# A change to a kernel

A Trainium2 kernel in Tile for eight cores. Each change is traced through the code before it is run; then its result is given, and at the end why.

## The inputs

From the reference program:

~~~python
kernel_name = 'mk_adaln_d1_jaxref_r8_09cd5b'
_drawn_inputs = setup_float32
def setup_float32(seed: int=0):
    np.random.seed(seed)
    _w = jnp.asarray
    def _L0_attn_setup():
        import jax, jax.numpy as jnp
        import numpy as np
        D = 128
        key = jax.random.key(0)
        ks = jax.random.split(key, 7)
        s = 1.0 / np.sqrt(D)
        return {'x': jax.random.normal(ks[0], (4, 256, D), dtype=jnp.float32), 'Wq': jax.random.uniform(ks[1], (D, D), jnp.float32, -s, s), 'bq': jax.random.uniform(ks[2], (D,), jnp.float32, -s, s), 'Wk': jax.random.uniform(ks[3], (D, D), jnp.float32, -s, s), 'bk': jax.random.uniform(ks[4], (D,), jnp.float32, -s, s), 'Wv': jax.random.uniform(ks[5], (D, D), jnp.float32, -s, s), 'bv': jax.random.uniform(ks[6], (D,), jnp.float32, -s, s)}
    _L0_attn_in = _L0_attn_setup()
    def _L0_ffn_setup():
        import jax, jax.numpy as jnp
        import numpy as np
        EMBED_DIM = 128
        HIDDEN_DIM = 512
        NUM_EXPERTS = 8
        TOP_K = 2
        key = jax.random.key(0)
        ks = jax.random.split(key, 4)
        std1 = float(np.sqrt(2.0 / EMBED_DIM))
        std2 = float(np.sqrt(2.0 / HIDDEN_DIM))
        x = jax.random.normal(ks[0], (1, 256, EMBED_DIM), dtype=jnp.float32)
        w_router = jax.random.normal(ks[1], (EMBED_DIM, NUM_EXPERTS), dtype=jnp.float32) * 0.02
        w1 = jax.random.normal(ks[2], (NUM_EXPERTS, EMBED_DIM, HIDDEN_DIM), dtype=jnp.float32) * std1
        b1 = jnp.zeros((NUM_EXPERTS, HIDDEN_DIM), dtype=jnp.float32)
        w2 = jax.random.normal(ks[3], (NUM_EXPERTS, HIDDEN_DIM, EMBED_DIM), dtype=jnp.float32) * std2
        b2 = jnp.zeros((NUM_EXPERTS, EMBED_DIM), dtype=jnp.float32)
        return {'x': x, 'w_router': w_router, 'w1': w1, 'b1': b1, 'w2': w2, 'b2': b2}
    _L0_ffn_in = _L0_ffn_setup()
    _L0_c = _w((lambda *s: np.random.randn(*s).astype(np.float32) * 0.05)(4, 128))
    _L0_wmod = _w((lambda *s: np.random.randn(*s).astype(np.float32) * 0.05)(128, 6 * 128) * 128 ** (-0.5))
    _d = {'L0_attn_x': _L0_attn_in['x'], 'L0_attn_Wq': _L0_attn_in['Wq'], 'L0_attn_bq': _L0_attn_in['bq'], 'L0_attn_Wk': _L0_attn_in['Wk'], 'L0_attn_bk': _L0_attn_in['bk'], 'L0_attn_Wv': _L0_attn_in['Wv'], 'L0_attn_bv': _L0_attn_in['bv'], 'L0_ffn_w_router': _L0_ffn_in['w_router'], 'L0_ffn_w1': _L0_ffn_in['w1'], 'L0_ffn_b1': _L0_ffn_in['b1'], 'L0_ffn_w2': _L0_ffn_in['w2'], 'L0_ffn_b2': _L0_ffn_in['b2'], 'L0_c': _L0_c, 'L0_wmod': _L0_wmod}
    _x0 = _d['L0_attn_x']
    _d['L0_attn_x'] = jax.random.normal(jax.random.fold_in(jax.random.key(0), 1), (4, 1024, 128), dtype=_x0.dtype)
    del _x0
    return _d
def setup_float32(seed=0):
    import zlib
    import numpy as np
    out = dict(_drawn_inputs(seed))
    spreads = {'L0_ffn_b1': (0.0, 0.8), 'L0_ffn_b2': (0.0, 0.8)}
    factors = {'L0_attn_bq': 3.924, 'L0_attn_bk': 8.0, 'L0_attn_bv': 3.66}
    for name, (base, spread) in spreads.items():
        noise = np.random.default_rng([zlib.crc32(name.encode()), seed]).standard_normal(out[name].shape)
        drawn = base * np.exp(spread * noise) if base else spread * noise
        out[name] = jnp.asarray(drawn.astype(out[name].dtype))
    for name, factor in factors.items():
        out[name] = (out[name] * factor).astype(out[name].dtype)
    return out
def setup_inputs():
    return {k: jnp.asarray(v).astype(jnp.bfloat16) for k, v in setup_float32(0).items()}
~~~

## The kernel

This version passes the check below.

~~~python
from contextlib import ExitStack
import concourse.bass as bass
from concourse import mybir
from concourse.libnrt import (
    PhysicalAddress,
    get_dma_mask_from_physical,
    logical_to_physical_core_id,
)
ACT = mybir.ActivationFunctionType
ALU = mybir.AluOpType
AX = mybir.AxisListType
BF16 = mybir.dt.bfloat16
F32 = mybir.dt.float32
U32 = mybir.dt.uint32
P = 128
D = 128
E = 8
H = 512
NC = 8
T = 4
ARMS = 256
PIECES = ((0, 2), (2, 2))
NT = 2 * T
def input_shard_spec():
    batch = ("core_a", "core_b")
    return {
        "L0_attn_x": (batch, None, None),
        "L0_c": (batch, None),
    }
def _send_plan(arm):
    rank = arm.logical % NC
    node = arm.node_id_4
    base = arm.logical - rank
    phys = [logical_to_physical_core_id(base + r, node, trn_type="TRN2") for r in range(NC)]
    masks = [get_dma_mask_from_physical(phys[r], phys[0]) for r in range(NC)]
    return rank, PhysicalAddress.from_phys(phys[0], node_id=node), masks
def kernel(tc, ins, outs):
    nc = tc.nc
    out = outs[0]
    x = ins["L0_attn_x"]
    ET = mybir.EngineType
    with ExitStack() as ctx:
        const = ctx.enter_context(tc.sbuf_pool(name="const", bufs=1))
        work = ctx.enter_context(tc.sbuf_pool(name="work", bufs=2))
        gpool = ctx.enter_context(tc.sbuf_pool(name="gpool", bufs=3))
        psT = ctx.enter_context(tc.psum_pool(name="psT", bufs=2))
        psM = ctx.enter_context(tc.psum_pool(name="psM", bufs=2))
        def big():
            return psS.tile([P, 1024], F32, name="big", tag="big")
        def stt(dtype=F32):
            return psT.tile([P, 512], dtype, name="stt", tag="stt")
        def mid(dtype=F32):
            return psM.tile([P, 512], dtype, name="mid", tag="mid")
        front = ExitStack()
        attn = ExitStack()
        ps1 = front.enter_context(tc.psum_pool(name="ps1", bufs=1))
        ps_t = [ps1.tile([P, 512], BF16, name=f"ps_t{g}", tag=f"t{g}") for g in range(3)]
        ps_x = mid()
        ps_g = ps1.tile([P, 512], F32, name="ps_g")
        every = [const.tile([P, NC, n * D], BF16, name=f"every{t0}") for t0, n in PIECES]
        for ev in every:
            nc.vector.memset(ev[:].bitcast(U32), 0)
        with tc.manual_schedule():
            junk = const.tile([P, 512], BF16, name="junk")
            nc.gpsimd.memset(junk[:], 0.5)
            ident = const.tile([P, P], BF16, name="ident")
            nc.gpsimd.memset(ident[:], 1.0)
            nc.gpsimd.affine_select(
                out=ident[:], in_=ident[:], compare_op=ALU.is_equal, fill=0.0, base=0,
                pattern=[[-1, P]], channel_multiplier=1,
            )
            epst = const.tile([P, 1], F32, name="epst")
            nc.gpsimd.memset(epst[:], 1e-5)
            one4 = const.tile([P, 4], F32, name="one4")
            nc.gpsimd.memset(one4[:, 0:4:2], 0.0)
            nc.gpsimd.memset(one4[:, 1:4:2], 1.0)
            ones = const.tile([P, P], BF16, name="ones")
            nc.gpsimd.memset(ones[:], 1.0)
            eidx = const.tile([P, E], F32, name="eidx")
            nc.gpsimd.iota(eidx[:], pattern=[[1, E]], base=0, channel_multiplier=0,
                           allow_small_or_imprecise_dtypes=True)
            mhalf = const.tile([P, 2], F32, name="mhalf")
            nc.gpsimd.memset(mhalf[:], -0.5)
            vt = const.tile([P, NT, D + 1], BF16, name="vt")
            nc.gpsimd.memset(vt[:, :, D : D + 1], 1.0)
        cc = ctx.enter_context(
            tc.collective(replica_groups=[list(range(NC))], shared_outs=[ev[:] for ev in every], sems=2)
        )
        recv = cc.sems
        with tc.manual_schedule():
            nc.scalar.preload_act_table_set("natural_log_exp_and_others")
            xs = const.tile([P, 2, T, D], BF16, name="xs")
            x_v = x.rearrange("b (h p j) d -> (b p) h j d", h=2, p=P, j=T)
            nc.sync.dma_start(out=xs[:, 0], in_=x_v[:, 0])
            nc.scalar.dma_start(out=xs[:, 1], in_=x_v[:, 1])
            ccol = const.tile([P, 1], BF16, name="ccol")
            nc.sync.dma_start(out=ccol[:], in_=ins["L0_c"].rearrange("b d -> d b"))
            wmod = const.tile([P, 6, D], BF16, name="wmod")
            nc.scalar.dma_start(out=wmod[:], in_=ins["L0_wmod"].rearrange("k (s d) -> k s d", s=6))
            wq = const.tile([P, D], BF16, name="wq")
            nc.sync.dma_start(out=wq[:], in_=ins["L0_attn_Wq"][:, :])
            wk = const.tile([P, D], BF16, name="wk")
            nc.scalar.dma_start(out=wk[:], in_=ins["L0_attn_Wk"][:, :])
            wv = const.tile([P, D], BF16, name="wv")
            nc.sync.dma_start(out=wv[:], in_=ins["L0_attn_Wv"][:, :])
            bq = const.tile([P, 1], BF16, name="bq")
            nc.sync.dma_start(out=bq[:], in_=ins["L0_attn_bq"].rearrange("(d o) -> d o", o=1))
            bvb = const.tile([P, D], BF16, name="bvb")
            nc.sync.dma_start(
                out=bvb[:], in_=ins["L0_attn_bv"].rearrange("(o d) -> o d", o=1).broadcast_to([P, D])
            )
            rank_sp = nc.sync.partition_id()
            half = rank_sp % 2
            half_pe = nc.tensor.partition_id() % 2
            xo = const.tile([P, T, D], BF16, name="xo")
            nc.sync.dma_start(
                out=xo[:],
                in_=x[:, bass.ds(half * (T * P), T * P), :].rearrange("b (p j) d -> (b p) j d", p=P),
            )
            w1 = const.tile([P, E, P, 4], BF16, name="w1")
            w2 = const.tile([P, E, 4, D], BF16, name="w2")
            wr = const.tile([P, E], BF16, name="wr")
            b1 = const.tile([P, E, 4], BF16, name="b1")
            b2 = const.tile([E, D], BF16, name="b2")
            for g in range(0, E, 2):
                nc.sync.dma_start(
                    out=w2[:, g : g + 2],
                    in_=ins["L0_ffn_w2"][g : g + 2].rearrange("e (p c) d -> p e c d", p=P),
                )
                if g == 0:
                    nc.sync.dma_start(out=b2[:], in_=ins["L0_ffn_b2"][:, :])
                    nc.sync.dma_start(out=wr[:], in_=ins["L0_ffn_w_router"][:, :])
                    nc.sync.dma_start(out=b1[:], in_=ins["L0_ffn_b1"].rearrange("e (p c) -> p e c", p=P))
                nc.sync.dma_start(
                    out=w1[:, g : g + 2],
                    in_=ins["L0_ffn_w1"][g : g + 2].rearrange("e d (p c) -> d e p c", p=P),
                )
            ce = const.tile([P, 1], F32, name="ce")
            nc.scalar.activation(out=ce[:], in_=ccol[:], func=ACT.Exp, scale=-1.0)
            xt = xs[:].rearrange("p h j d -> p (h j) d")
            st = const.tile([P, NT, 6], F32, name="st")
            mean = const.tile([P, NT], F32, name="mean")
            var = const.tile([P, NT], F32, name="var")
            dif = const.tile([P, NT], F32, name="dif")
            rstd = const.tile([P, NT], F32, name="rstd")
            lnv = const.tile([P, NT], F32, name="lnv")
            sc = const.tile([P, P], BF16, name="sc")
            def bn(t):
                nc.vector.bn_stats(out=st[:, t], in_=xt[:, t])
            def agg0(g):
                s = slice(g * 4, g * 4 + 4)
                nc.vector.tensor_tensor(out=dif[:, s], in0=st[:, s, 1], in1=st[:, s, 4], op=ALU.subtract)
                nc.vector.tensor_tensor(out=mean[:, s], in0=st[:, s, 1], in1=st[:, s, 4], op=ALU.add)
                nc.vector.tensor_tensor(out=var[:, s], in0=st[:, s, 2], in1=st[:, s, 5], op=ALU.add)
            def agg1(g):
                s = slice(g * 4, g * 4 + 4)
                nc.vector.scalar_tensor_tensor(
                    out=dif[:, s], in0=dif[:, s], scalar=32.0, in1=dif[:, s], op0=ALU.mult, op1=ALU.mult
                )
                nc.vector.tensor_scalar(
                    out=mean[:, s], in0=mean[:, s], scalar1=0.5, scalar2=None, op0=ALU.mult
                )
            def agg2(g):
                s = slice(g * 4, g * 4 + 4)
                nc.vector.tensor_tensor(out=var[:, s], in0=var[:, s], in1=dif[:, s], op=ALU.add)
                nc.scalar.activation(out=lnv[:, s], in_=var[:, s], func=ACT.Ln, scale=1.0 / D, bias=epst[:])
                nc.scalar.activation(out=rstd[:, s], in_=lnv[:, s], func=ACT.Exp, scale=-0.5)
            def warm(k, n=512, dst=None):
                dst = ps_x if dst is None else dst
                for _ in range(k):
                    nc.tensor.matmul(dst[:, 0:n], lhsT=junk[:, 0:P], rhs=junk[:, 0:n], start=True, stop=True)
            warm(6)
            ps_w = mid()
            nc.tensor.matmul(ps_w[:, 0:128], lhsT=wq[:], rhs=wk[:], start=True, stop=True)
            nc.tensor.matmul(ps_w[:, 128:129], lhsT=wk[:], rhs=bq[:], start=True, stop=True)
            mqk = const.tile([P, D], BF16, name="mqk")
            uq = const.tile([P, 1], F32, name="uq")
            ps_v = stt(BF16)
            nc.tensor.transpose(ps_v[:, 0:128], wv[:], ident[:])
            warm(2)
            for t in range(5):
                bn(t)
            agg0(0)
            bn(5)
            agg1(0)
            bn(6)
            agg2(0)
            nc.scalar.copy(out=mqk[:], in_=ps_w[:, 0:128])
            nc.scalar.copy(out=uq[:], in_=ps_w[:, 128:129])
            bn(7)
            nc.vector.tensor_scalar(out=ce[:], in0=ce[:], scalar1=1.0, scalar2=None, op0=ALU.add)
            agg0(1)
            nc.vector.reciprocal(out=ce[:], in_=ce[:])
            agg1(1)
            nc.vector.tensor_scalar(
                out=sc[:], in0=ccol[:].to_broadcast([P, P]), scalar1=ce[:], scalar2=None, op0=ALU.mult
            )
            agg2(1)
            ps_m = stt()
            for i, s in enumerate((0, 1, 3, 4)):
                nc.tensor.matmul(ps_m[:, i : i + 1], lhsT=wmod[:, s], rhs=sc[:, 0:1], start=True, stop=True)
            for i, s in enumerate((2, 5)):
                nc.tensor.matmul(ps_g[:, i * D : i * D + D], lhsT=sc[:], rhs=wmod[:, s], start=True, stop=True)
            modc = const.tile([P, 4], F32, name="modc")
            gsg = const.tile([P, 2, D], F32, name="gsg")
            gab = const.tile([P, 2, D], F32, name="gab")
            gate = const.tile([P, 2, D], F32, name="gate")
            def gate_op(i, step):
                raw = ps_g[:, i * D : i * D + D]
                if step == 0:
                    nc.vector.tensor_scalar(
                        out=gsg[:, i], in0=raw, scalar1=0.0, scalar2=-0.5, op0=ALU.is_ge, op1=ALU.add
                    )
                elif step == 1:
                    nc.vector.scalar_tensor_tensor(
                        out=gab[:, i], in0=raw, scalar=4.0, in1=gsg[:, i], op0=ALU.mult, op1=ALU.mult
                    )
                else:
                    nc.vector.scalar_tensor_tensor(
                        out=gate[:, i], in0=gab[:, i], scalar=0.5, in1=gsg[:, i], op0=ALU.max, op1=ALU.mult
                    )
            xn = const.tile([P, NT, D], BF16, name="xn")
            hT = const.tile([P, NT, P], BF16, name="hT")
            groups = ((0, 4), (4, 2), (6, 2))
            def xn_tile(t):
                nc.vector.tensor_scalar(
                    out=xn[:, t], in0=xt[:, t], scalar1=mean[:, t : t + 1], scalar2=rstd[:, t : t + 1],
                    op0=ALU.subtract, op1=ALU.mult,
                )
                g = 0 if t < 4 else (t - 4) // 2 + 1
                i = t - groups[g][0]
                nc.tensor.transpose(ps_t[g][:, i * P : (i + 1) * P], xn[:, t], ident[:])
            def modulate(g):
                t0, n = groups[g]
                dst = hT[:, t0 : t0 + n]
                src = ps_t[g][:, 0 : n * P].rearrange("p (j t) -> p j t", j=n)
                if g < 2:
                    nc.scalar.activation(
                        out=dst, in_=src, func=ACT.Identity, scale=modc[:, 1:2], bias=modc[:, 0:1]
                    )
                else:
                    nc.vector.tensor_scalar(
                        out=dst, in0=src, scalar1=modc[:, 1:2], scalar2=modc[:, 0:1], op0=ALU.mult, op1=ALU.add
                    )
            for t in range(8):
                xn_tile(t)
                if t == 1:
                    nc.vector.tensor_tensor(out=modc[:], in0=ps_m[:, 0:4], in1=one4[:], op=ALU.add)
                if t == 3:
                    modulate(0)
                if t == 5:
                    modulate(1)
                warm(1, 128)
            gate_op(0, 0)
            modulate(2)
            gate_op(0, 1)
            warm(2)
            gate_op(0, 2)
            xb = const.tile([P, T, D], F32, name="xb")
            gbv = const.tile([P, D], F32, name="gbv")
            nc.gpsimd.tensor_tensor(out=gbv[:], in0=bvb[:], in1=gate[:, 0], op=ALU.mult)
            for t in range(T):
                nc.gpsimd.tensor_tensor(out=xb[:, t], in0=xo[:, t], in1=gbv[:], op=ALU.add)
            hTf = hT[:].rearrange("p t q -> p (t q)")
            ps_q0, ps_q1 = mid(), mid()
            nc.tensor.matmul(ps_q0[:, 0:P], lhsT=mqk[:], rhs=hTf[:, bass.ds(half_pe * (T * P), P)],
                             start=True, stop=True)
            nc.tensor.matmul(ps_q1[:, 0 : 3 * P], lhsT=mqk[:], rhs=hTf[:, bass.ds(half_pe * (T * P) + P, 3 * P)],
                             start=True, stop=True)
            qT = const.tile([P, T * P], BF16, name="qT")
            nc.vector.tensor_scalar(
                out=qT[:, 0:P], in0=ps_q0[:, 0:P], scalar1=uq[:], scalar2=None, op0=ALU.add
            )
            wvT = const.tile([P, D], BF16, name="wvT")
            nc.vector.tensor_tensor(out=wvT[:], in0=ps_v[:, 0:128], in1=gate[:, 0], op=ALU.mult)
            nc.scalar.activation(out=qT[:, P:512], in_=ps_q1[:, 0 : 3 * P], func=ACT.Identity, bias=uq[:])
            for i in range(3):
                gate_op(1, i)
            gbb = const.tile([P, D], BF16, name="gbb")
            nc.gpsimd.tensor_copy(out=gbb[:], in_=gate[:, 1])
            b2g = const.tile([E, D], BF16, name="b2g")
            nc.gpsimd.tensor_tensor(out=b2g[:], in0=b2[:], in1=gbb[0:E, :], op=ALU.mult)
            w2g = const.tile([P, E, 4, D], BF16, name="w2g")
            def gate_w2(e):
                for c in range(4):
                    nc.gpsimd.tensor_tensor(out=w2g[:, e, c], in0=w2[:, e, c], in1=gbb[:], op=ALU.mult)
            for e in range(5):
                gate_w2(e)
            x1 = const.tile([P, T, D], F32, name="x1")
            h2T = const.tile([P, T, P], BF16, name="h2T")
            dgs, pTs, pso = {}, {}, {}
            s2 = const.tile([P, T, 6], F32, name="s2")
            mv = const.tile([P, T, 2], F32, name="mv")
            ve = const.tile([P, T], F32, name="ve")
            r2 = const.tile([P, T], F32, name="r2")
            rs = const.tile([P, T], F32, name="rs")
            nmx = const.tile([P, T], F32, name="nmx")
            def scores(t):
                ps_s = big()
                for g in range(2):
                    nc.tensor.matmul(
                        ps_s[:, g * 512 : (g + 1) * 512], lhsT=qT[:, t * P : (t + 1) * P],
                        rhs=hTf[:, g * 512 : (g + 1) * 512], start=True, stop=True,
                    )
                nc.vector.tensor_reduce(
                    out=nmx[:, t : t + 1], in_=ps_s[:], axis=AX.X, op=ALU.max, negate=True
                )
            def diag(t):
                dgs[t] = work.tile([P, P], BF16, name="dg", tag="dg")
                nc.scalar.activation(out=dgs[t][:], in_=ident[:], func=ACT.Identity, scale=nmx[:, t : t + 1])
            def scores_t(t, between=None):
                pT = work.tile([P, NT, P], BF16, name="pT", tag="pT")
                for g in range(2):
                    ps_st = stt()
                    for k in range(4):
                        o = ps_st[:, k * P : (k + 1) * P]
                        nc.tensor.matmul(o, lhsT=hT[:, g * 4 + k], rhs=qT[:, t * P : (t + 1) * P],
                                         start=True, stop=False)
                        nc.tensor.matmul(o, lhsT=ones[:], rhs=dgs[t][:], start=False, stop=True)
                    nc.scalar.activation(
                        out=pT[:, g * 4 : g * 4 + 4].rearrange("p t q -> p (t q)"), in_=ps_st[:], func=ACT.Exp
                    )
                    if g == 0 and between is not None:
                        diag(between)
                pTs[t] = pT
            def attend(t):
                ps_o = mid()
                for kt in range(NT):
                    nc.tensor.matmul(
                        ps_o[:, 0 : D + 1], lhsT=pTs[t][:, kt], rhs=vt[:, kt], start=(kt == 0), stop=(kt == NT - 1)
                    )
                pso[t] = ps_o
            def ln2(t, steps):
                c = slice(t, t + 1)
                for step in steps:
                    if step == "r":
                        nc.vector.reciprocal(out=rs[:, c], in_=pso[t][:, D : D + 1])
                    elif step == "x":
                        nc.vector.scalar_tensor_tensor(
                            out=x1[:, t], in0=pso[t][:, 0:D], scalar=rs[:, c], in1=xb[:, t],
                            op0=ALU.mult, op1=ALU.add,
                        )
                    elif step == "s":
                        nc.vector.bn_stats(out=s2[:, t], in_=x1[:, t])
                    elif step == "a":
                        nc.vector.bn_aggr(out=mv[:, t], in_=s2[:, t])
                    elif step == "v":
                        nc.vector.tensor_scalar(
                            out=ve[:, c], in0=mv[:, t, 1:2], scalar1=1e-5, scalar2=None, op0=ALU.add
                        )
                        nc.gpsimd.tensor_tensor(out=r2[:, c], in0=ve[:, c], in1=mhalf[:, 0:1], op=ALU.pow)
                    else:
                        xn2 = work.tile([P, D], BF16, name="xn2", tag="xn2")
                        nc.vector.tensor_scalar(
                            out=xn2[:], in0=x1[:, t], scalar1=mv[:, t, 0:1], scalar2=r2[:, c],
                            op0=ALU.subtract, op1=ALU.mult,
                        )
                        if t % 2 == 0:
                            ps_h[t // 2] = stt(BF16)
                        nc.tensor.transpose(
                            ps_h[t // 2][:, (t % 2) * P : (t % 2 + 1) * P], xn2[:], ident[:]
                        )
            ps_h = {}
            def ln2_out(g):
                nc.vector.tensor_scalar(
                    out=h2T[:, 2 * g : 2 * g + 2],
                    in0=ps_h[g][:, 0 : 2 * P].rearrange("p (t q) -> p t q", t=2),
                    scalar1=modc[:, 3:4], scalar2=modc[:, 2:3], op0=ALU.mult, op1=ALU.add,
                )
            front.close()
            psS = attn.enter_context(tc.psum_pool(name="psS", bufs=2, reuse_waits="tile"))
            scores(0)
            scores(1)
            ps_vv = [stt() for _ in range(2)]
            for t in range(NT):
                nc.tensor.matmul(ps_vv[t // 4][:, (t % 4) * P : (t % 4 + 1) * P], lhsT=hT[:, t], rhs=wvT[:],
                                 start=True, stop=True)
            diag(0)
            for g in range(2):
                nc.scalar.copy(
                    out=vt[:, g * 4 : g * 4 + 4, 0:D], in_=ps_vv[g][:].rearrange("p (t d) -> p t d", t=4)
                )
            scores(2)
            scores_t(0, between=1)
            scores(3)
            scores_t(1, between=2)
            attend(0)
            scores_t(2, between=3)
            attend(1)
            ln2(0, "rxsav")
            ln2(1, "rx")
            scores_t(3)
            nc.scalar.preload_act_table_set("gelu_apprx_tanh_and_others")
            ln2(0, "n")
            ln2(1, "sav")
            gate_w2(5)
            attend(2)
            attend(3)
            ln2(2, "rx")
            ln2(1, "n")
            ln2(2, "s")
            ln2_out(0)
            ln2(2, "av")
            ln2(3, "rxsav")
            for e in range(6, 8):
                gate_w2(e)
            mine = [const.tile([P, n, D], BF16, name=f"mine{t0}") for t0, n in PIECES]
            acc = const.tile([P, T, D], F32, name="acc")
            wt = const.tile([P, T, E], F32, name="wt")
            h2f = h2T[:].rearrange("p t q -> p (t q)")
            gts = {}
            def up_part(u, part):
                e, t0, n = u
                if u not in gts:
                    gts[u] = gpool.tile([P, 4, T * P], BF16, name="gt", tag="gt")
                w = n * P
                for i in range(2):
                    c = part * 2 + i
                    ps = psF.tile([P, 512], F32, name="up", tag="up")
                    nc.tensor.matmul(ps[:, 0:w], lhsT=w1[:, e, :, c],
                                     rhs=h2f[:, t0 * P : t0 * P + w], start=True, stop=True)
                    nc.scalar.activation(
                        out=gts[u][:, c, 0:w], in_=ps[:, 0:w], func=ACT.Gelu_apprx_tanh,
                        bias=b1[:, e, c : c + 1],
                    )
            ps2 = {}
            def down(u, ts):
                e, t0, n = u
                if u not in ps2:
                    ps2[u] = mid() if u == units[2] else stt()
                for t in ts:
                    for c in range(4):
                        nc.tensor.matmul(
                            ps2[u][:, t * P : (t + 1) * P], lhsT=gts[u][:, c, t * P : (t + 1) * P],
                            rhs=w2g[:, e, c], start=(c == 0), stop=(c == 3),
                        )
            def combine(u):
                e, t0, n = u
                for t in range(n):
                    tt = t0 + t
                    piece = 0 if tt < PIECES[1][0] else 1
                    nc.vector.scalar_tensor_tensor(
                        out=acc[:, tt] if e < E - 1 else mine[piece][:, tt - PIECES[piece][0]],
                        in0=ps2[u][:, t * P : (t + 1) * P], scalar=wt[:, tt, e : e + 1], in1=x1[:, tt] if e == 0 else acc[:, tt],
                        op0=ALU.mult, op1=ALU.add,
                    )
            units = [(0, 0, 2), (1, 0, 2), (0, 2, 2), (1, 2, 2)] + [(e, 0, 4) for e in range(2, 6)]
            units += [(e, t0, n) for t0, n in PIECES for e in (6, 7)]
            attn.close()
            psF = ctx.enter_context(tc.psum_pool(name="psF", bufs=4, reuse_waits="tile"))
            up_part(units[0], 0)
            up_part(units[0], 1)
            ln2(2, "n")
            warm(3, dst=stt())
            ln2(3, "n")
            ln2_out(1)
            ps_l = mid()
            up_part(units[1], 0)
            for t in range(T):
                nc.tensor.matmul(ps_l[:, t * E : (t + 1) * E], lhsT=h2T[:, t], rhs=wr[:], start=True, stop=True)
            up_part(units[1], 1)
            down(units[0], (0, 1))
            lg = const.tile([P, T, E], F32, name="lg")
            nc.vector.tensor_copy(out=lg[:], in_=ps_l[:, 0 : T * E].rearrange("p (t e) -> p t e", t=T))
            top = const.tile([P, T, E], F32, name="top")
            tix = const.tile([P, T, E], U32, name="tix")
            for t in range(T):
                nc.vector.max(out=top[:, t], in_=lg[:, t])
            ld = const.tile([P, T, E], F32, name="ld")
            nc.vector.tensor_tensor(
                out=ld[:], in0=lg[:], in1=top[:, :, 0:1].to_broadcast([P, T, E]), op=ALU.subtract
            )
            for t in range(T):
                nc.vector.max_index(out=tix[:, t], in_max=top[:, t], in_values=lg[:, t])
            th = const.tile([P, T, E], F32, name="th")
            nc.scalar.activation(out=th[:], in_=ld[:], func=ACT.Tanh, scale=0.5)
            tif = const.tile([P, T, 2], F32, name="tif")
            nc.vector.tensor_copy(out=tif[:], in_=tix[:, :, 0:2])
            den = const.tile([P, T, E], F32, name="den")
            nc.vector.tensor_scalar(out=den[:], in0=th[:], scalar1=-1.0, scalar2=1.0, op0=ALU.mult, op1=ALU.add)
            mk = const.tile([P, 2, T, E], F32, name="mk")
            eb = eidx[:].rearrange("p (o e) -> p o e", o=1).to_broadcast([P, T, E])
            for k in range(2):
                nc.vector.tensor_tensor(
                    out=mk[:, k], in0=eb, in1=tif[:, :, k : k + 1].to_broadcast([P, T, E]), op=ALU.is_equal
                )
            nc.vector.reciprocal(out=den[:], in_=den[:])
            nc.vector.tensor_tensor(out=mk[:, 0], in0=mk[:, 0], in1=mk[:, 1], op=ALU.add)
            pe = const.tile([P, T, E], F32, name="pe")
            nc.vector.scalar_tensor_tensor(out=pe[:], in0=th[:], scalar=1.0, in1=den[:], op0=ALU.add, op1=ALU.mult)
            sm = const.tile([P, T], F32, name="sm")
            nc.vector.tensor_reduce(out=sm[:], in_=pe[:], axis=AX.X, op=ALU.add)
            nc.vector.tensor_tensor(out=pe[:], in0=pe[:], in1=mk[:, 0], op=ALU.mult)
            nc.vector.reciprocal(out=sm[:], in_=sm[:])
            nc.vector.tensor_tensor(
                out=wt[:], in0=pe[:], in1=sm[:].rearrange("p (t o) -> p t o", o=1).to_broadcast([P, T, E]),
                op=ALU.mult,
            )
            wtb = const.tile([P, T, E], BF16, name="wtb")
            nc.vector.tensor_copy(out=wtb[:], in_=wt[:])
            ps_wt, ps_b = None, None
            for i in range(1, len(units)):
                u = units[i]
                ts = tuple(range(u[2]))
                nxt = units[i + 1] if i + 1 < len(units) else None
                if nxt:
                    up_part(nxt, 0)
                down(u, ts[: len(ts) // 2])
                if nxt:
                    up_part(nxt, 1)
                down(u, ts[len(ts) // 2 :])
                if i == 3:
                    for v in units[:4]:
                        combine(v)
                elif i == 4:
                    ps_wt = mid(BF16)
                    for t in range(T):
                        nc.tensor.transpose(ps_wt[0:E, t * P : (t + 1) * P], wtb[:, t], ident[:])
                    wT = const.tile([E, T, P], BF16, name="wT")
                    nc.vector.tensor_copy(out=wT[:], in_=ps_wt[0:E, :].rearrange("p (t q) -> p t q", t=T))
                    combine(u)
                elif i == 5:
                    ps_b = mid()
                    for t in range(T):
                        nc.tensor.matmul(ps_b[:, t * P : (t + 1) * P], lhsT=wT[:, t], rhs=b2g[:],
                                         start=True, stop=True)
                    combine(u)
                    nc.vector.tensor_tensor(
                        out=acc[:], in0=ps_b[:].rearrange("p (t d) -> p t d", t=T), in1=acc[:], op=ALU.add
                    )
                elif i > 5:
                    combine(u)
        out_v = out.rearrange("b (h p j) d -> p (b h) (j d)", h=2, p=P)
        for i, (t0, n) in enumerate(PIECES):
            mine_f = mine[i][:].rearrange("p t d -> p (t d)")
            for arm in tc.SwitchCoreId([mybir.EngineType.Pool], n=ARMS):
                rank, pa, masks = _send_plan(arm)
                if rank == 0:
                    if i == 0:
                        cc.wait_entry_barrier(synchronizes=[ev[:] for ev in every])
                    total = sum(bin(m).count("1") for m in masks[1:])
                    cc.wait_inc(recv[i], total, acquire=[every[i][:]])
                else:
                    cc.remote_dma(
                        every[i][:, rank], mine_f, remote_sem=recv[i],
                        pid=pa.pnc, routing_id=pa.rid, dma_engine_mask=masks[rank],
                    )
            with tc.If(rank_sp == 0):
                nc.sync.dma_start(out=out_v[:, 0, t0 * D : (t0 + n) * D], in_=mine_f)
                nc.sync.dma_start(out=out_v[:, 1:NC, t0 * D : (t0 + n) * D], in_=every[i][:, 1:NC])
~~~

## The check

Each version is built for the chip and then run in the instruction-level simulator with its race detector on. The run must end, and the outputs must be finite and agree with the reference within bounds. A version can fail by a data race, a semaphore race, a deadlock, NaN or inf, wrong values, a read of memory that it has not written, or a refusal by the build. The simulator fills memory that was never written with NaN and refuses most reads of bytes that still belong to an earlier tile. Tile gives a tile its slot at its first write; tiles of one tag take their slots in the order in which the code first writes them, while other ready work may be reordered; a deadlock over slots is found when the kernel is built.

## Change 1, to the kernel above

~~~diff
--- before.py
+++ after.py
@@ -222,11 +222,18 @@
             xn = const.tile([P, NT, D], BF16, name="xn")
             hT = const.tile([P, NT, P], BF16, name="hT")
             groups = ((0, 4), (4, 2), (6, 2))
+            nmr3 = const.tile([P, 1], F32, name="nmr3")
             def xn_tile(t):
-                nc.vector.tensor_scalar(
-                    out=xn[:, t], in0=xt[:, t], scalar1=mean[:, t : t + 1], scalar2=rstd[:, t : t + 1],
-                    op0=ALU.subtract, op1=ALU.mult,
-                )
+                if t == 3:
+                    nc.scalar.activation(
+                        out=xn[:, t], in_=xt[:, t], func=ACT.Identity, scale=rstd[:, t : t + 1], bias=nmr3[:]
+                    )
+                else:
+                    eng = nc.gpsimd if t == 7 else nc.vector
+                    eng.tensor_scalar(
+                        out=xn[:, t], in0=xt[:, t], scalar1=mean[:, t : t + 1], scalar2=rstd[:, t : t + 1],
+                        op0=ALU.subtract, op1=ALU.mult,
+                    )
                 g = 0 if t < 4 else (t - 4) // 2 + 1
                 i = t - groups[g][0]
                 nc.tensor.transpose(ps_t[g][:, i * P : (i + 1) * P], xn[:, t], ident[:])
@@ -242,6 +249,9 @@
                     nc.vector.tensor_scalar(
                         out=dst, in0=src, scalar1=modc[:, 1:2], scalar2=modc[:, 0:1], op0=ALU.mult, op1=ALU.add
                     )
+            nc.vector.scalar_tensor_tensor(
+                out=nmr3[:], in0=mean[:, 3:4], scalar=-1.0, in1=rstd[:, 3:4], op0=ALU.mult, op1=ALU.mult
+            )
             for t in range(8):
                 xn_tile(t)
                 if t == 1:
@@ -253,14 +263,7 @@
                 warm(1, 128)
             gate_op(0, 0)
             modulate(2)
-            gate_op(0, 1)
             warm(2)
-            gate_op(0, 2)
-            xb = const.tile([P, T, D], F32, name="xb")
-            gbv = const.tile([P, D], F32, name="gbv")
-            nc.gpsimd.tensor_tensor(out=gbv[:], in0=bvb[:], in1=gate[:, 0], op=ALU.mult)
-            for t in range(T):
-                nc.gpsimd.tensor_tensor(out=xb[:, t], in0=xo[:, t], in1=gbv[:], op=ALU.add)
             hTf = hT[:].rearrange("p t q -> p (t q)")
             ps_q0, ps_q1 = mid(), mid()
             nc.tensor.matmul(ps_q0[:, 0:P], lhsT=mqk[:], rhs=hTf[:, bass.ds(half_pe * (T * P), P)],
@@ -271,21 +274,16 @@
             nc.vector.tensor_scalar(
                 out=qT[:, 0:P], in0=ps_q0[:, 0:P], scalar1=uq[:], scalar2=None, op0=ALU.add
             )
+            gate_op(0, 1)
+            gate_op(0, 2)
             wvT = const.tile([P, D], BF16, name="wvT")
             nc.vector.tensor_tensor(out=wvT[:], in0=ps_v[:, 0:128], in1=gate[:, 0], op=ALU.mult)
             nc.scalar.activation(out=qT[:, P:512], in_=ps_q1[:, 0 : 3 * P], func=ACT.Identity, bias=uq[:])
-            for i in range(3):
-                gate_op(1, i)
-            gbb = const.tile([P, D], BF16, name="gbb")
-            nc.gpsimd.tensor_copy(out=gbb[:], in_=gate[:, 1])
-            b2g = const.tile([E, D], BF16, name="b2g")
-            nc.gpsimd.tensor_tensor(out=b2g[:], in0=b2[:], in1=gbb[0:E, :], op=ALU.mult)
-            w2g = const.tile([P, E, 4, D], BF16, name="w2g")
-            def gate_w2(e):
-                for c in range(4):
-                    nc.gpsimd.tensor_tensor(out=w2g[:, e, c], in0=w2[:, e, c], in1=gbb[:], op=ALU.mult)
-            for e in range(5):
-                gate_w2(e)
+            xb = const.tile([P, T, D], F32, name="xb")
+            gbv = const.tile([P, D], F32, name="gbv")
+            nc.gpsimd.tensor_tensor(out=gbv[:], in0=bvb[:], in1=gate[:, 0], op=ALU.mult)
+            for t in range(T):
+                nc.gpsimd.tensor_tensor(out=xb[:, t], in0=xo[:, t], in1=gbv[:], op=ALU.add)
             x1 = const.tile([P, T, D], F32, name="x1")
             h2T = const.tile([P, T, P], BF16, name="h2T")
             dgs, pTs, pso = {}, {}, {}
@@ -371,6 +369,18 @@
             psS = attn.enter_context(tc.psum_pool(name="psS", bufs=2, reuse_waits="tile"))
             scores(0)
             scores(1)
+            for i in range(3):
+                gate_op(1, i)
+            gbb = const.tile([P, D], BF16, name="gbb")
+            nc.gpsimd.tensor_copy(out=gbb[:], in_=gate[:, 1])
+            b2g = const.tile([E, D], BF16, name="b2g")
+            nc.gpsimd.tensor_tensor(out=b2g[:], in0=b2[:], in1=gbb[0:E, :], op=ALU.mult)
+            w2g = const.tile([P, E, 4, D], BF16, name="w2g")
+            def gate_w2(e):
+                for c in range(4):
+                    nc.gpsimd.tensor_tensor(out=w2g[:, e, c], in0=w2[:, e, c], in1=gbb[:], op=ALU.mult)
+            for e in range(2):
+                gate_w2(e)
             ps_vv = [stt() for _ in range(2)]
             for t in range(NT):
                 nc.tensor.matmul(ps_vv[t // 4][:, (t % 4) * P : (t % 4 + 1) * P], lhsT=hT[:, t], rhs=wvT[:],
@@ -393,7 +403,6 @@
             nc.scalar.preload_act_table_set("gelu_apprx_tanh_and_others")
             ln2(0, "n")
             ln2(1, "sav")
-            gate_w2(5)
             attend(2)
             attend(3)
             ln2(2, "rx")
@@ -402,7 +411,7 @@
             ln2_out(0)
             ln2(2, "av")
             ln2(3, "rxsav")
-            for e in range(6, 8):
+            for e in range(2, 8):
                 gate_w2(e)
             mine = [const.tile([P, n, D], BF16, name=f"mine{t0}") for t0, n in PIECES]
             acc = const.tile([P, T, D], F32, name="acc")
@@ -450,12 +459,12 @@
             psF = ctx.enter_context(tc.psum_pool(name="psF", bufs=4, reuse_waits="tile"))
             up_part(units[0], 0)
             up_part(units[0], 1)
+            warm(3, dst=stt())
             ln2(2, "n")
-            warm(3, dst=stt())
+            up_part(units[1], 0)
             ln2(3, "n")
             ln2_out(1)
             ps_l = mid()
-            up_part(units[1], 0)
             for t in range(T):
                 nc.tensor.matmul(ps_l[:, t * E : (t + 1) * E], lhsT=h2T[:, t], rhs=wr[:], start=True, stop=True)
             up_part(units[1], 1)
~~~

### Trace

1. The hunks, in order.
   - (a) A new `nmr3` [P,1] F32 in `const`. `xn_tile(3)` moves to ScalarE, `xn_tile(7)` moves to GpSimd, and the rest stay on VectorE.
   - (b) A VectorE op writes `nmr3` from `mean[:, 3:4]` and `rstd[:, 3:4]`.
   - (c) `gate_op(0, 1)`, `gate_op(0, 2)`, `xb` and `gbv` leave the place after `modulate(2)`.
   - (d) The two gate steps land after the first `qT` write. `gbv` and `xb` land after the second, and the `gate_op(1, i)`, `gbb`, `b2g`, `w2g` block leaves.
   - (e) That block reappears after `scores(1)`, with two `gate_w2` calls. It reads `ps_g` in pool `ps1`.
   - (f) `gate_w2(5)` is dropped, and the late loop becomes `range(2, 8)`.
   - (g) `warm(3, dst=stt())` moves before `ln2(2, "n")`, and `up_part(units[1], 0)` moves before `ln2(3, "n")`. Tags `stt` and `up` are touched.

2. Hunk (a), tile 3. ScalarE computes `rstd*x + nmr3`, with `nmr3 = (mean * -1.0) * rstd`, so the result is `(x - mean) * rstd`. The Trainium skill's ScalarE page gives `func(scale * in + bias)` with [128,1] pointer operands for both. The writer of `nmr3` stands before the `for t in range(8)` loop, and `agg2(0)` wrote `rstd[:, 0:4]` earlier. Value and order are sound.

3. Hunk (a), tile 7. The GpSimd `tensor_scalar` has input `xt`, scalars `mean` and `rstd`, and output `xn`, all in SBUF, so no PSUM operand reaches GpSimd. The transpose of `xn[:, 7]` writes `ps_t[2]` columns 128:256 (g=2, i=1), as before. Tile's tracked dependency covers the change of producer. This closes.

4. Hunks (c) and (d). `gate_op(0, 0)` still writes `gsg[:, 0]` before step 1 reads it, and step 2 writes `gate[:, 0]` before `wvT` and `gbv` read it. `xb` is first read by `ln2(0, "rxsav")`, far below its new place. Group 0 reads `ps_g[:, 0:128]` while `ps1` is open. Nothing is lost here.

5. Hunk (e), the pool lifetime. `ps_g = ps1.tile([P, 512], F32, name="ps_g")` belongs to `ps1`, entered on `front`. The order after the change is:
   - `front.close()`
   - `psS = attn.enter_context(tc.psum_pool(name="psS", bufs=2, reuse_waits="tile"))`
   - `scores(0)`, `scores(1)`
   - `gate_op(1, 0)`, `gate_op(1, 1)`, `gate_op(1, 2)`

   `raw = ps_g[:, i * D : i * D + D]` with i=1 is columns 128:256. Steps 0 and 1 read `raw`; step 2 reads only `gab` and `gsg`. Two reads of `ps_g` now stand after its pool closed. In the earlier text all three stood before `front.close()`.

6. Are the bytes of `ps_g` reused by then? PSUM has 8 banks of 2 KiB per partition.
   - `psT` holds 2 slots and `psM` holds 2 slots, one bank each, making 4 banks.
   - `ps1` holds `t0`, `t1`, `t2` (1 KiB each, padded to a bank) and `ps_g` (2 KiB), making 4 banks.
   - `psS` has 2 slots of [P, 1024] F32, 4 KiB or two banks each, making 4 banks.

   While `psT` and `psM` stay open, `psS` can only lie on the four banks of `ps1`. `scores(0)` writes one slot and `scores(1)` the other, so between them all four banks are claimed, that of `ps_g` included. No placement spares it.

7. Which `scores` call meets `ps_g`? In allocation order `t0`, `t1`, `t2`, `ps_g`, the second slot covers `t2` and `ps_g`, so `scores(1)` would meet it. In another order it is `scores(0)`. Both stand before `gate_op(1, 0)`, so the choice does not matter.

8. What orders these accesses? The whole region is under `with tc.manual_schedule():`, so VectorE keeps the written order: `tensor_reduce` of scores 0, `tensor_reduce` of scores 1, then `gate_op(1, 0)`. A tile's release depends on all its accessors, so the release of `ps_g` needs `gate_op(1, 1)`. Traced for the second slot:
   - The `scores(1)` matmuls need their slot, which needs the release of `ps_g`.
   - That release needs `gate_op(1, 1)` on VectorE.
   - `gate_op(1, 1)` stands behind `tensor_reduce(... nmx[:, 1:2] ...)` on the same queue.
   - That reduce reads `ps_s`, which the waiting matmuls write.

   This is a closed ring of four. With `ps_g` under the first slot, the ring closes through `nmx[:, 0:1]` instead.

9. Could the ring be broken by releasing at the close instead? Then `gate_op(1, 0)` would read a bank already holding `scores` products, which is another tile's data under a dead name. That is also a failure, of another class. The rule on accessors points to the ring, and `reuse_waits="tile"` fits a wait on each old tile.

10. Hunk (f). `gate_w2(0..1)` and then `range(2, 8)` write all eight experts, and every `down` stands below. `gbb` and `b2g` are written before `gate_w2` and `ps_b`. Coverage is complete.

11. Hunk (g), tag `stt`, 2 slots. The order is `ps_h[0]`, the warm tile, `ps_h[1]`, then `down(units[0])`. `ps_h[1]` takes over from `ps_h[0]`, whose last reader `ln2_out(0)` stands earlier. `down` takes over from the warm tile, which has no later use. No ring forms here.

12. Hunk (g), tag `up`, 4 slots. `units[0]` takes four and `units[1]` part 0 reuses two after their Gelu reads. It reads `h2f[:, 0:256]`, written by `ln2_out(0)`, so the earlier place is safe. `nmr3` adds 32 bytes per partition.

13. Weighing. The only fault is `gate_op(1, i)` moved past `front.close()` and both `scores` calls. It is certain on any schedule that keeps VectorE's written order, since `psS` needs every bank of `ps1`. The first failure expected is a slot deadlock found at build; a refused stale read of `ps_g` is the second possibility.

Verdict before the run: it deadlocks (chance of passing: 3 in 100).

### Result

The version deadlocked.

~~~text
concourse.bass_interp.DeadlockException: Deadlock detected!
Core 0, ins I-312, BassTilePoolBoundary (release boundary of pool ps1) from kernel.py::368 deadlocked waiting for instruction I-325, InstTensorScalarPtr from kernel.py::215 to complete in instruction I-312
Core 0, ins I-312, BassTilePoolBoundary (release boundary of pool ps1) from kernel.py::368 deadlocked waiting for instruction I-324, InstTensorScalarPtr from kernel.py::211 to complete in instruction I-312
Core 0, ins I-312, BassTilePoolBoundary (release boundary of pool ps1) from kernel.py::368 deadlocked waiting for instruction I-1508, BassTileRelease from test.py::544 to start in instruction I-312
Core 0, ins I-313, BassTilePoolBoundary (alloc boundary of pool psS) from kernel.py::369 deadlocked waiting for instruction I-312, BassTilePoolBoundary (release boundary of pool ps1) from kernel.py::368 to start in instruction I-313
Core 0, ins I-317, InstMatmult from kernel.py::299 deadlocked waiting for instruction I-313, BassTilePoolBoundary (alloc boundary of pool psS) from kernel.py::369 to complete in instruction I-317
Core 0, ins I-318, InstMatmult from kernel.py::299 deadlocked waiting for instruction I-313, BassTilePoolBoundary (alloc boundary of pool psS) from kernel.py::369 to complete in instruction I-318
Core 0, ins I-318, InstMatmult from kernel.py::299 deadlocked waiting for instruction I-317, InstMatmult from kernel.py::299 to start in instruction I-318
Core 0, ins I-319, InstTensorReduce from kernel.py::303 deadlocked waiting for instruction I-313, BassTilePoolBoundary (alloc boundary of pool psS) from kernel.py::369 to complete in instruction I-319
Core 0, ins I-319, InstTensorReduce from kernel.py::
~~~

## Trying a fix

Steps 5 and 8 found it. I-312, the `ps1` boundary, awaits I-324 and I-325, the two `ps_g` reads. I-313 awaits I-312, and I-317, I-318 and I-319 await I-313, so the ring closes at `scores(0)`. The reads must precede `front.close()`; just before it is latest.

~~~diff
--- before.py
+++ after.py
@@ -366,10 +366,10 @@
                     scalar1=modc[:, 3:4], scalar2=modc[:, 2:3], op0=ALU.mult, op1=ALU.add,
                 )
+            for i in range(3):
+                gate_op(1, i)
             front.close()
             psS = attn.enter_context(tc.psum_pool(name="psS", bufs=2, reuse_waits="tile"))
             scores(0)
             scores(1)
-            for i in range(3):
-                gate_op(1, i)
             gbb = const.tile([P, D], BF16, name="gbb")
             nc.gpsimd.tensor_copy(out=gbb[:], in_=gate[:, 1])
~~~

The three gate steps then need only `ps_g` and the gate tiles, all written earlier, so VectorE finishes them without any `psS` tile and the boundary of `ps1` can pass. The GpSimd block keeps its late place and still follows `gate[:, 1]`. No tile or slot is added. The remaining risk is a second fault hidden so far in the moved `xn` tiles or the reordered `stt` and `up` writes; steps 2, 3, 11 and 12 find none. Chance of passing: 91 in 100.

The patched version passed the check.

The run confirms that the deadlock is gone and that the hidden second fault the forecast allowed for did not show; the patched version was not run on a chip. The patch cures the fault. It gives up the late place of all three `gate_op(1, i)` steps, although step 2 reads only `gab` and `gsg` and could have stayed after the close. The try's "The reads must precede `front.close()`" is stricter than the message supports: the ring needs the reads behind the `scores(0)` reduce on VectorE, and a place between the close and `scores(0)` was not run.

## Why change 1 failed

The deciding rule, as the message shows it: a pool opened over a closed pool waits at one boundary for the accessors of the closed pool's tiles, those that the code writes after the close included. Before the change all three `gate_op(1, i)` calls stood before `front.close()`. On VectorE they were therefore ahead of every reduce that needs `psS`, and the boundary waited for nothing behind itself. After the change the two reads stand on VectorE behind the `scores(0)` reduce. The printed part of the message ends before that hop; the written order under `tc.manual_schedule()` supplies it.

On a chip. The build stops while the instructions are being ordered, so no program exists and nothing reaches a chip.

The trace in hindsight. The forecast before the first run was right. Step 5 found the two reads of `ps_g` after the close and step 8 built a ring from them.

Step 7 is false in part: "the second slot covers `t2` and `ps_g`, so `scores(1)` would meet it". The wait is per pool, so `scores(0)` is held whatever the bank order. The last line of step 8 likewise makes the ring depend on the slot; the reduce into `nmx[:, 0:1]` is held in every bank order.

Step 9's doubt, release at the close and a stale read, is settled by the message: the boundary waits for the late reads. Its reading of `reuse_waits="tile"` was a guess. The bank count of 4 + 4 recounts correctly.

To carry over. When a change moves an operation past the close of a PSUM pool, check each operand for a tile of that pool, and whether the operation waits, through its data or its place on an in-order queue, for work that needs the pool opened next over those banks.
